# Depthwise convolution split into four 32-row matmul tiles, with compact taps and a new order of early PSUM jobs

A Trainium2 kernel in raw Bass, reviewed for correctness before it was run.

## The reference

~~~python
import numpy as np
import jax
import jax.numpy as jnp
def _softmax(x, axis=-1):
    return jax.nn.softmax(x, axis=axis)
def _gelu(x):
    return jax.nn.gelu(x, approximate=True)
def _silu(x):
    return jax.nn.silu(x)
def _sigmoid(x):
    return jax.nn.sigmoid(x)
def _layernorm(x, axis=-1, eps=1e-05):
    m = jnp.mean(x, axis=axis, keepdims=True)
    v = jnp.var(x, axis=axis, keepdims=True)
    return (x - m) / jnp.sqrt(v + eps)
def _scatter_add(tgt, idx, src, axis=0):
    return tgt.at[idx].add(src)
def _segment_sum(src, seg, n):
    return jax.ops.segment_sum(src, seg, n)
kernel_name = 'mk_conv_preact_d2_conv_nhwc256_r4_a4f553'
def setup_inputs(seed: int=0):
    np.random.seed(seed)
    _w = jnp.asarray
    def _rec_inputs():
        import jax
        import jax.numpy as jnp
        _gk = jax.random.key(seed)
        x = -0.000125 + 0.9999 * jax.random.normal(jax.random.fold_in(_gk, 1), (8, 32, 32, 64), jnp.float32)
        return x
    x = _rec_inputs()
    def _L0_conv_setup():
        import jax, jax.numpy as jnp
        import numpy as np
        B, H, W, C = (8, 32, 32, 64)
        K, DT, EPS = (5, 0.2, 0.001)
        LAM2 = 4.0
        def _dwconv(x, w):
            k = w.reshape(3, 3, 1, C)
            return jax.lax.conv_general_dilated(x, k, (1, 1), 'SAME', dimension_numbers=('NHWC', 'HWIO', 'NHWC'), feature_group_count=C)
        def _bn(x, gamma, beta, mean, var):
            return (x - mean) * jax.lax.rsqrt(var + EPS) * gamma + beta
        def _sobel(x):
            xp = jnp.pad(x, ((0, 0), (1, 1), (1, 1), (0, 0)), mode='reflect')
            top, mid, bot = (xp[:, :-2], xp[:, 1:-1], xp[:, 2:])
            gy = bot[:, :, :-2] + 2 * bot[:, :, 1:-1] + bot[:, :, 2:] - (top[:, :, :-2] + 2 * top[:, :, 1:-1] + top[:, :, 2:])
            gx = top[:, :, 2:] + 2 * mid[:, :, 2:] + bot[:, :, 2:] - (top[:, :, :-2] + 2 * mid[:, :, :-2] + bot[:, :, :-2])
            return (gy, gx)
        key = jax.random.key(seed)
        ks = jax.random.split(key, 6)
        f = jnp.float32
        d = {}
        d['s0'] = jax.random.normal(ks[0], (B, H, W, C), f)
        d['wg'] = jax.random.normal(ks[1], (3, 3, C), f) * 0.1
        d['wg1'] = jax.random.normal(ks[2], (3, 3, C), f) * 0.1
        for i, p in enumerate(['g', 'g1', 'out']):
            k4 = jax.random.split(ks[3 + i], 4)
            d[p + '_gamma'] = 1.0 + 0.1 * jax.random.normal(k4[0], (C,), f)
            d[p + '_beta'] = 0.1 * jax.random.normal(k4[1], (C,), f)
            d[p + '_mean'] = 0.1 * jax.random.normal(k4[2], (C,), f)
            d[p + '_var'] = 0.5 + jax.random.uniform(k4[3], (C,), f)
        return d
    _L0_conv_all = _L0_conv_setup()
    _L0_conv_in = {k: v for k, v in _L0_conv_all.items() if k in ('wg', 'wg1', 'g_gamma', 'g_beta', 'g_mean', 'g_var', 'g1_gamma', 'g1_beta', 'g1_mean', 'g1_var', 'out_gamma', 'out_beta', 'out_mean', 'out_var')}
    del _L0_conv_all
    def _L1_conv_setup():
        import jax, jax.numpy as jnp
        import numpy as np
        def _threshold(w):
            return 0.7 * jnp.mean(jnp.abs(w))
        def _compute_alpha(w):
            t = _threshold(w)
            kept = jnp.where(w > t, w, 0.0) + jnp.where(w < -t, w, 0.0)
            kept_abs = jnp.abs(kept)
            n = jnp.sum((kept_abs > 0).astype(w.dtype))
            return jnp.sum(kept_abs) / n
        def _ternary(w):
            t = _threshold(w)
            return jnp.sign(jnp.sign(w + t) + jnp.sign(w - t))
        key = jax.random.key(seed)
        k1, k2 = jax.random.split(key)
        x = jax.random.normal(k1, (16, 56, 56, 64), dtype=jnp.float32)
        W = jax.random.normal(k2, (3, 3, 64, 64), dtype=jnp.float32) * 0.02
        b = jnp.zeros((64,), dtype=jnp.float32)
        return {'x': x, 'W': W, 'b': b}
    _L1_conv_all = _L1_conv_setup()
    _L1_conv_in = {k: v for k, v in _L1_conv_all.items() if k in ('W', 'b')}
    del _L1_conv_all
    return {'x': x, 'L0_conv_wg': _L0_conv_in['wg'], 'L0_conv_wg1': _L0_conv_in['wg1'], 'L0_conv_g_gamma': _L0_conv_in['g_gamma'], 'L0_conv_g_beta': _L0_conv_in['g_beta'], 'L0_conv_g_mean': _L0_conv_in['g_mean'], 'L0_conv_g_var': _L0_conv_in['g_var'], 'L0_conv_g1_gamma': _L0_conv_in['g1_gamma'], 'L0_conv_g1_beta': _L0_conv_in['g1_beta'], 'L0_conv_g1_mean': _L0_conv_in['g1_mean'], 'L0_conv_g1_var': _L0_conv_in['g1_var'], 'L0_conv_out_gamma': _L0_conv_in['out_gamma'], 'L0_conv_out_beta': _L0_conv_in['out_beta'], 'L0_conv_out_mean': _L0_conv_in['out_mean'], 'L0_conv_out_var': _L0_conv_in['out_var'], 'L1_conv_W': _L1_conv_in['W'], 'L1_conv_b': _L1_conv_in['b']}
def reference(x, L0_conv_wg, L0_conv_wg1, L0_conv_g_gamma, L0_conv_g_beta, L0_conv_g_mean, L0_conv_g_var, L0_conv_g1_gamma, L0_conv_g1_beta, L0_conv_g1_mean, L0_conv_g1_var, L0_conv_out_gamma, L0_conv_out_beta, L0_conv_out_mean, L0_conv_out_var, L1_conv_W, L1_conv_b):
    import jax
    import jax.numpy as jnp
    def _L0_conv_ref(s0, wg, wg1, g_gamma, g_beta, g_mean, g_var, g1_gamma, g1_beta, g1_mean, g1_var, out_gamma, out_beta, out_mean, out_var):
        import jax, jax.numpy as jnp
        import numpy as np
        B, H, W, C = (8, 32, 32, 64)
        K, DT, EPS = (5, 0.2, 0.001)
        LAM2 = 4.0
        def _dwconv(x, w):
            k = w.reshape(3, 3, 1, C)
            return jax.lax.conv_general_dilated(x, k, (1, 1), 'SAME', dimension_numbers=('NHWC', 'HWIO', 'NHWC'), feature_group_count=C)
        def _bn(x, gamma, beta, mean, var):
            return (x - mean) * jax.lax.rsqrt(var + EPS) * gamma + beta
        def _sobel(x):
            xp = jnp.pad(x, ((0, 0), (1, 1), (1, 1), (0, 0)), mode='reflect')
            top, mid, bot = (xp[:, :-2], xp[:, 1:-1], xp[:, 2:])
            gy = bot[:, :, :-2] + 2 * bot[:, :, 1:-1] + bot[:, :, 2:] - (top[:, :, :-2] + 2 * top[:, :, 1:-1] + top[:, :, 2:])
            gx = top[:, :, 2:] + 2 * mid[:, :, 2:] + bot[:, :, 2:] - (top[:, :, :-2] + 2 * mid[:, :, :-2] + bot[:, :, :-2])
            return (gy, gx)
        fsrc = s0
        h = s0
        h0 = fsrc
        g = jax.nn.relu(_bn(_dwconv(h, wg), g_gamma, g_beta, g_mean, g_var))
        g1 = jax.nn.relu(_bn(_dwconv(h, wg1), g1_gamma, g1_beta, g1_mean, g1_var))
        gy, gx = _sobel(h)
        Dx = 1.0 / (gy * gy / LAM2 + 1.0)
        Dy = 1.0 / (gx * gx / LAM2 + 1.0)
        ux = 0.5 * (jnp.roll(g, 1, axis=2) - jnp.roll(g, -1, axis=2))
        vy = 0.5 * (jnp.roll(g1, 1, axis=3) - jnp.roll(g1, -1, axis=3))
        Ax, Ay = (g * DT, g1 * DT)
        Bx, By = (Dx * DT, Dy * DT)
        E = (ux + vy) * DT
        D = 1.0 / (1.0 + 2.0 * Bx + 2.0 * By)
        cm_x, cp_x = (-Ax + 2.0 * Bx, Ax + 2.0 * Bx)
        cm_y, cp_y = (-Ay + 2.0 * By, Ay + 2.0 * By)
        c0 = 1.0 - 2.0 * Bx - 2.0 * By
        for _ in range(K):
            prev = h
            h = D * (c0 * h0 - 2.0 * E * h + cm_x * jnp.roll(h, 1, axis=2) + cp_x * jnp.roll(h, -1, axis=2) + cm_y * jnp.roll(h, 1, axis=3) + cp_y * jnp.roll(h, -1, axis=3))
            h = h + D * (2.0 * DT) * fsrc
            h0 = prev
        return jax.nn.relu(_bn(h, out_gamma, out_beta, out_mean, out_var))
    def _L1_conv_ref(x, W, b):
        import jax, jax.numpy as jnp
        import numpy as np
        def _threshold(w):
            return 0.7 * jnp.mean(jnp.abs(w))
        def _compute_alpha(w):
            t = _threshold(w)
            kept = jnp.where(w > t, w, 0.0) + jnp.where(w < -t, w, 0.0)
            kept_abs = jnp.abs(kept)
            n = jnp.sum((kept_abs > 0).astype(w.dtype))
            return jnp.sum(kept_abs) / n
        def _ternary(w):
            t = _threshold(w)
            return jnp.sign(jnp.sign(w + t) + jnp.sign(w - t))
        alpha = _compute_alpha(W)
        w_q = alpha * _ternary(W)
        y = jax.lax.conv_general_dilated(x, w_q, window_strides=(1, 1), padding='SAME', dimension_numbers=('NHWC', 'HWIO', 'NHWC'))
        return jax.nn.relu(y + b)
    def _gn(v, G=32, eps=1e-05):
        B_, H_, W_, C_ = v.shape
        g = v.reshape(B_, H_, W_, G, C_ // G)
        m = jnp.mean(g, axis=(1, 2, 4), keepdims=True)
        s = jnp.var(g, axis=(1, 2, 4), keepdims=True)
        return ((g - m) / jnp.sqrt(s + eps)).reshape(v.shape)
    def _ln_c(v, eps=1e-06):
        m = jnp.mean(v, axis=-1, keepdims=True)
        s = jnp.var(v, axis=-1, keepdims=True)
        return (v - m) / jnp.sqrt(s + eps)
    def _ln_t(v, eps=1e-05):
        m = jnp.mean(v, axis=-1, keepdims=True)
        s = jnp.var(v, axis=-1, keepdims=True)
        return (v - m) / jnp.sqrt(s + eps)
    def _to_tokens(v):
        B_, H_, W_, C_ = v.shape
        return v.reshape(B_, H_ * W_, C_)
    def _from_tokens(t, like):
        return t.reshape(like.shape)
    x = x + _L0_conv_ref(_gn(x), L0_conv_wg, L0_conv_wg1, L0_conv_g_gamma, L0_conv_g_beta, L0_conv_g_mean, L0_conv_g_var, L0_conv_g1_gamma, L0_conv_g1_beta, L0_conv_g1_mean, L0_conv_g1_var, L0_conv_out_gamma, L0_conv_out_beta, L0_conv_out_mean, L0_conv_out_var)
    x = x + _L1_conv_ref(_gn(x), L1_conv_W, L1_conv_b)
    return x
_drawn_inputs = setup_inputs
def setup_inputs(seed=0):
    import zlib
    import numpy as np
    out = dict(_drawn_inputs(seed))
    spreads = {'L1_conv_b': (0.0, 0.1)}
    factors = {'L0_conv_g_gamma': 8.0,
     'L0_conv_g_beta': 3.87,
     'L0_conv_g_mean': 3.414,
     'L0_conv_g_var': 4.706,
     'L0_conv_g1_gamma': 8.0,
     'L0_conv_g1_beta': 3.509,
     'L0_conv_g1_mean': 3.016,
     'L0_conv_g1_var': 6.689}
    for name, (base, spread) in spreads.items():
        noise = np.random.default_rng([zlib.crc32(name.encode()), seed]).standard_normal(out[name].shape)
        drawn = base * np.exp(spread * noise) if base else spread * noise
        out[name] = jnp.asarray(drawn.astype(out[name].dtype))
    for name, factor in factors.items():
        out[name] = (out[name] * factor).astype(out[name].dtype)
    return out
~~~

## The kernel before

This version passed the check below.

Parts that the change does not touch are left out, as marked.

~~~python
from contextlib import ExitStack
from concourse import mybir
B, H, W, C = 8, 32, 32, 64
TILES = 2
BT = B // TILES
N = W * C
HALF = N // 2
BANK = 512
CP = 4
CG = C // CP
PITCH = C + 2
ROWS = W + 2
STEPS = 5
NORMS = 2 * CG + 2 * C
DT = 0.2
BN_EPS, GN1_EPS, GN2_EPS = 1e-3, 1e-5, 1e-5
GROUPS = 32
PER_GROUP = H * W * (C // GROUPS)
PAIRS = W // 2
HP = H + 2
NCOEF = 7
A0, AE, FS, AXM, AXP, AYM, AYP = 1, 3, 0, 6, 4, 2, 5
RING = 3
SLOTS = 4
ORDER = [(0, 0), (1, 0), (0, 1), (2, 0), (1, 1), (3, 0), (2, 1), (4, 0), (3, 1), (4, 1)]
S = 1.0 / (2.0 * DT)
FAR = 200
def job_table():
    early = [("mean_0", 0), ("var_0", 1), ("mean_1", 2), ("gy_0_0", 3), ("gy_0_1", 0), ("var_1", 1), ("t2_0_0", 2),
             ("t2_0_1", 3), ("gx_0_0", 0), ("gx_0_1", 1), ("cv_0_0", 2), ("wsum", 3), ("cv_0_1", 3), ("cv_0_2", 0),
             ("cv_0_3", 1), ("alpha", 0), ("t2_1_0", 2), ("t2_1_1", 3), ("cv_1_0", 1), ("cv_1_1", 2), ("gy_1_0", 0),
             ("gy_1_1", 3), ("gx_1_0", 0), ("gx_1_1", 3), ("cv_1_2", 1), ("cv_1_3", 2)]
    jobs = list(early)
    def halves(name, t):
        return [(f"{name}_{t}_{h}", 2 * t + h) for h in range(2)]
    for i, (k, t) in enumerate(ORDER):
        if i == 1:
            jobs += [("dv_1_0", 2)] + halves("nat_0", 0) + [("dv_1_1", 3)]
        elif i and ORDER[i - 1][0] < STEPS - 1:
            jobs += halves(f"nat_{ORDER[i - 1][0]}", ORDER[i - 1][1])
        if (k, t) == (STEPS - 2, 1):
            jobs += halves("tx", 0)
        if (k, t) == (STEPS - 1, 1):
            jobs += [("mean2_0", 0), ("var2_0", 1), ("tx_1_0", 0), ("tx_1_1", 1)]
        jobs += halves(f"acc_{k}", t)
    jobs += [("cf_0_0", 2), ("mean2_1", 0), ("var2_1", 1), ("cf_0_1", 3), ("tb_0_0", 0)]
    quarter_slot = (2, 3, 0, 1)
# ... lines 48 to 50 left out
def network(nc, x, wide_taps, norms, matrices, out_cols, conv_w, out):
    f32, f32r, i32 = mybir.dt.float32, mybir.dt.float32r, mybir.dt.int32
    ALU, ACT, AX = mybir.AluOpType, mybir.ActivationFunctionType, mybir.AxisListType
# ... lines 54 to 60 left out
    with ExitStack() as ctx:
        def sb(name, shape, dt=f32):
            return ctx.enter_context(nc.sbuf_tensor(name, shape, dt))
        def sem(name):
            return ctx.enter_context(nc.semaphore(name))
# ... lines 66 to 68 left out
        with ExitStack() as first_use:
            s_parts = [first_use.enter_context(nc.sbuf_tensor(n, [128, N], f32r)) for n in ("hi_s", "lo_s")]
        with ExitStack() as second_use:
            first_two = [second_use.enter_context(nc.sbuf_tensor(f"first_two{t}", [128, N], f32))
# ... lines 73 to 83 left out
        shift_hi = sb("shift_hi", [128, 2 * C], f32r)
        shift_rows = sb("shift_rows", [128, 2 * C], f32r)
        ones_r = sb("ones_r", [128, 128], f32r)
        outp = sb("outp", [128, 5])
        outw = sb("outw", [128, 4])
        gsum = sb("gsum", [128, TILES, 5, GROUPS])
        rs_in = sb("rs_in", [128, NORMS])
        rs_ln = sb("rs_ln", [128, NORMS])
        rs_y = sb("rs_y", [128, NORMS])
        rs_t = sb("rs_t", [128, NORMS])
        wred = sb("wred", [128, 8])
        stats = sb("stats", [128, BT, 2, 6])
        mv = sb("mv", [128, TILES, BT, 2])
        minus1 = sb("minus1", [128, 1])
        gn2 = sb("gn2", [128, TILES, 6, BT])
        psum = ctx.enter_context(nc.psum_tensor("psum", [128, SLOTS, HALF], f32))
        x_in = [ring[:, t, :] for t in range(TILES)]
        square = ring[:, 2, :]
        taps_m = coef[:, 1, 0:6, :].rearrange("p a n -> p (a n)")\
            .rearrange("p (g y v n) -> p g y v n", g=CG, y=3, v=2)
        wl = coef[:, 1, 6, 0:9 * C]
        wabs = coef[:, 1, 6, 9 * C:18 * C]
        wtern = coef[:, 1, 6, 18 * C:27 * C]
        sT = [state[:, t, 1, :, :].rearrange("p r q -> p (r q)")[:, 0:CG * BT * HP]
              .rearrange("p (g r) -> p g r", g=CG) for t in range(TILES)]
        s_grouped = [ring[:, 0, :], ring[:, 1, :]]
        y_first = [coef[:, t, 4, :] for t in range(TILES)]
        gN = [coef[:, t, 6, :] for t in range(TILES)]
        g1N = [ring[:, 0, :], first_two[1][:, :]]
        def h_at(t, k, dw=0, dc=0, w0=0, w1=W):
            return state[:, t, k % 2, 1 + dw + w0:1 + dw + w1, 1 + dc:1 + dc + C]
        def turned(t, k, h):
            flat = state[:, t, k % 2, :, :].rearrange("p r q -> p (r q)")
            first = (0, ROWS * PITCH - HALF)[h]
            return flat[:, first:first + HALF]
        def wc(ap):
            return ap.rearrange("p (w c) -> p w c", c=C)
# ... lines 121 to 131 left out
        def by_rows(ap, t, i):
            first = PAIRS // out_parts[t] + 1
            return ap.rearrange("p (j r) -> p j r", j=PAIRS + 1)[:, slice(0, first) if i == 0 else slice(first, None)]
        def slot_ap(name):
            return psum[:, slot_of[name], :]
        taps_in = [sem(f"taps_in{q}") for q in range(4)]
# ... lines 138 to 167 left out
        def wait_job(eng, name):
            eng.wait_ge(pe_job, job_no[name] + 1)
        def wait_reader(eng, name):
            eng.wait_ge(slot_free[slot_of[name]], uses_before[name] + 1)
# ... lines 172 to 210 left out
        def _(pool):
            nc.gpsimd.memset(minus1[:, :], -1.0).then_inc(den_const, 1)
            nc.gpsimd.memset(ones[:, :], 1.0).then_inc(ones_ready, 1)
            nc.gpsimd.memset(shift_rows[:, :].bitcast(f32), 0.0).then_inc(zero_ready, 1)
            for t in range(TILES):
                for first in (0, (HP - 1) * BT):
                    nc.gpsimd.memset(sT[t][:, :, first:first + BT], 0.0).then_inc(s_pads, 1)
            nc.gpsimd.memset(dense_m[:, :, :, :].bitcast(f32), 0.0).then_inc(zero_ready, 1)
            for k, t in ORDER:
# ... lines 220 to 225 left out
            for half_of in (hi, lo):
                rows = half_of[:, :].bitcast(f32).rearrange("p (j r) -> p j r", j=PAIRS + 1)
                for first in (0, (HP - 1) * BT):
                    nc.gpsimd.memset(rows[:, :, first:first + BT], 0.0).then_inc(pads_ready, 1)
            for t in range(TILES):
                wait_job(pool, f"acc_{STEPS - 1}_{t}_1")
# ... lines 232 to 238 left out
        def _(act):
            steps, asked = [0], [0]
            def then(ins):
                steps[0] += 1
                ins.then_inc(act_step, 1)
                act.wait_ge(act_step, steps[0])
            def copy(dst, src, func=ACT.Copy, **kw):
                return nc.scalar.activation(dst, src, func, **kw)
            def rsqrt_first(p, n):
                asked[0] += 1
                act.wait_ge(rs_asked, asked[0])
                then(copy(rs_ln[0:p, 0:n], rs_in[0:p, 0:n], ACT.Ln))
                copy(rs_y[0:p, 0:n], rs_ln[0:p, 0:n], ACT.Exp, scale=-0.5).then_inc(rs_given, 1)
            def square_of(t):
                act.wait_ge(xm_ready, t + 1)
                copy(wc(square), h_at(t, 0), ACT.Square).then_inc(sq_ready, 1)
            def wrap(t, k, done):
                s = state[:, t, k % 2, :, :]
                copy(s[:, 0, 1:1 + C], s[:, W, 1:1 + C]).then_inc(done, 1)
                copy(s[:, W + 1, 1:1 + C], s[:, 1, 1:1 + C]).then_inc(done, 1)
                copy(s[:, 1:1 + W, 0:1], s[:, 1:1 + W, C:C + 1]).then_inc(done, 1)
                copy(s[:, 1:1 + W, C + 1:C + 2], s[:, 1:1 + W, 1:2]).then_inc(done, 1)
            def split_hi(t):
                act.wait_ge(s_ready, t + 1)
                wait_job(act, "gx_0_1")
                copy(wc(s_parts[0][:, :]), h_at(t, 0)).then_inc(s_hi, 1)
            def reorder(t):
                act.wait_ge(s_ready, t + 1)
                copy(s_grouped[t].rearrange("p (g a w) -> p w a g", a=CP, w=W),
                     h_at(t, 0).rearrange("p w (a g) -> p w a g", g=CG)).then_inc(s_reordered, 1)
            def to_depthwise(t, h):
                name = f"t2_{t}_{h}"
                wait_job(act, name)
                groups = slice(h * (CG // 2), (h + 1) * (CG // 2))
                frees(copy(sT[t][:, groups, BT:BT + 128], slot_ap(name).rearrange("p (g r) -> p g r", r=128)), name)
            def scale_taps(groups):
                act.wait_ge(scales_ready, 1)
                for cg in groups:
                    act.wait_ge(taps_in[cg // 4], 16)
                    for conv in range(2):
                        taps = taps_m[:, cg, :, conv, :]
                        copy(taps, taps, ACT.Identity, scale=scales[:, conv, cg:cg + 1]).then_inc(taps_ready, 1)
            def sobel_square(t, g, h):
                name = f"{('gy', 'gx')[g]}_{t}_{h}"
                wait_job(act, name)
                frees(copy(half(coef[:, t, g, :], h), slot_ap(name), ACT.Square, scale=0.5 * S ** 0.5), name)
            def to_natural(t, q):
                name = f"cv_{t}_{q}"
                wait_job(act, name)
                if t:
                    wait_job(act, "gx_1_1")
                src = slot_ap(name).rearrange("p (g v a w) -> p v w a g", v=2, a=CP, w=W)
                for v, g in enumerate((gN, g1N)):
                    dst = g[t].rearrange("p (w a g) -> p w a g", a=CP, g=CG)[:, :, :, 4 * q:4 * q + 4]
                    ins = copy(dst, src[:, v], ACT.Relu)
                frees(ins, name)
            def reciprocal_first(t):
                act.wait_ge(u_ready, t + 1)
                act.wait_ge(den_const, 1)
                if t:
                    wait_job(act, "cv_1_3")
                then(copy(y_first[t], coef[:, t, 2, :], ACT.Ln, bias=minus1[:, 0:1]))
                copy(y_first[t], y_first[t], ACT.Exp, scale=-1.0).then_inc(y_ready, 1)
            def d_of(t):
                act.wait_ge(sb_ready, t + 1)
                copy(coef[:, t, 0, :], coef[:, t, 2, :], bias=1.0).then_inc(d_ready, 1)
                copy(coef[:, t, A0, :], coef[:, t, 2, :], scale=2.0, bias=1.0).then_inc(d_ready, 1)
            act.dma_start(bn[:, :, :].rearrange("p k n -> p (k n)"), norms).then_inc(bn_in, 16)
            act.dma_start(mats[:, :, :].rearrange("p m n -> p (m n)"), matrices).then_inc(mats_in, 16)
            nc.scalar.preload_act_table_set("natural_log_exp_and_others")
            rsqrt_first(128, NORMS)
            act.wait_ge(ones_ready, 1)
            copy(ones_r[:, :], ones[:, :]).then_inc(ones_r_ready, 1)
            act.wait_ge(mats_in, 16)
            for i, (m, scale) in enumerate(((smooth, 1.0), (smooth, -1.0), (diff, 1.0), (diff, 2.0))):
                copy(sobel_m[:, i, :], m, scale=scale).then_inc(sobel_m_ready, 1)
            square_of(0)
            rsqrt_first(128, GROUPS)
            scale_taps(range(0, 4))
            reorder(0)
            scale_taps(range(4, 6))
            sobel_square(0, 0, 0)
            square_of(1)
            sobel_square(0, 0, 1)
            to_depthwise(0, 0)
            to_depthwise(0, 1)
            rsqrt_first(128, GROUPS)
            sobel_square(0, 1, 0)
            sobel_square(0, 1, 1)
            scale_taps(range(6, 8))
            act.wait_ge(wl_in, 32)
            copy(wabs, wl, ACT.Abs, accum_out=wred[:, 0:1]).then_inc(wabs_ready, 1)
            split_hi(1)
            scale_taps(range(8, 12))
            reciprocal_first(0)
            scale_taps(range(12, 16))
            reorder(1)
            to_natural(0, 0)
            to_natural(0, 1)
            wrap(0, 0, s_halo)
            d_of(0)
            to_natural(0, 2)
            to_natural(0, 3)
            to_depthwise(1, 0)
            to_depthwise(1, 1)
            wrap(1, 0, s_halo)
            act.wait_ge(tern_ready, 1)
            act.wait_ge(zero_ready, 2)
            tern = wtern.rearrange("p (y x o) -> p y x o", y=3, x=3)
            for b, k, m, dx in ((0, 0, 0, 0), (0, 1, 0, 1), (0, 1, 1, 0), (1, 0, 0, 2), (1, 0, 1, 1), (1, 1, 1, 2)):
                copy(dense_m[64 * k:64 * k + 64, b, :, 64 * m:64 * m + 64], tern[64 * k:64 * k + 64, :, dx, :])\
                    .then_inc(dense_m_ready, 1)
            for g in range(2):
                for h in range(2):
                    sobel_square(1, g, h)
            act.wait_ge(dense_m_ready, 6)
            to_natural(1, 0)
            wait_reader(act, "gx_1_0")
            wait_reader(act, "gx_1_1")
            copy(coef[:, 1, 2, :], coef[:, 1, 1, :], bias=(1.0 + 2 * DT) * S).then_inc(shifted_ready, 1)
            to_natural(1, 1)
            to_natural(1, 2)
            to_natural(1, 3)
            reciprocal_first(1)
            rsqrt_first(128, 1)
            def relu_bn_out(t, h):
                name = f"acc_{STEPS - 1}_{t}_{h}"
                wait_job(act, name)
                frees(copy(half(coef[:, t, 0, :], h), slot_ap(name), ACT.Relu, scale=outw[:, 2:3],
                           bias=outw[:, 3:4]), name)
            def normalise(t):
                act.wait_ge(norm_ready, t + 1)
                x1 = coef[:, t, 2, :].rearrange("p (j h b) -> p j h b", b=BT, h=H)
                to = odd_pairs(t).rearrange("p (j h b) -> p j h b", b=BT, h=H)
                for b in range(BT - 1):
                    copy(to[0:64, 1:, :, b], x1[64:128, :, :, b], ACT.Identity, scale=gn2[64:128, t, 3, b:b + 1],
                         bias=gn2[64:128, t, 4, b:b + 1]).then_inc(xn_ready, 1)
            def upper_half(t):
                act.wait_ge(pads_ready, 4)
# ... lines 378 to 380 left out
                for h in range(2):
                    if t:
                        wait_job(act, f"cf_0_{h}")
                    copy(by_rows(hi[:, :], t, h)[:, :, BT:BT + 128], by_rows(odd_pairs(t), t, h)).then_inc(xh_ready, 1)
            def relu_dense(t, h):
                act.wait_ge(alpha_ready, 1)
                name = f"cf_{t}_{h}"
                wait_job(act, name)
# ... lines 389 to 437 left out
        def _(dve):
            steps, asked = [0], [0]
            V = nc.vector
# ... lines 441 to 452 left out
            def stt(out_ap, in0, scalar, in1, op0, op1):
                return V.scalar_tensor_tensor(out=out_ap, in0=in0, scalar=scalar, in1=in1, op0=op0, op1=op1)
            def leave(name):
                frees(V.memset(wred[:, 6:7], 0.0), name)
            def ask_rsqrt(ask):
                asked[0] += 1
                signal(ask, rs_asked, asked[0])
            def rsqrt(p, n, dst, ask=None):
                if ask is not None:
                    ask_rsqrt(ask)
# ... lines 463 to 515 left out
            dve.wait_ge(zero_ready, 1)
            V.tensor_copy(shift_rows[0:1, :], shift[0:1, :]).then_inc(shift_ready, 1)
            signal(V.tensor_copy(shift_hi[32:33, :], shift[32:33, :]), shift_hi_ready, 1)
            V.tensor_tensor(shift_rows[32:33, :], shift[32:33, :], shift_hi[32:33, :].bitcast(f32), ALU.subtract)\
# ... lines 520 to 529 left out
            def ternary():
                wait_job(dve, "wsum")
                ins = V.tensor_scalar(wred[:, 1:2], slot_ap("wsum")[:, 0:1], 1.0 / (2 * 9 * C * C), 0.7, ALU.mult,
                                      ALU.mult)
                frees(ins, "wsum")
                wait_reader(dve, "wsum")
                then(V.tensor_scalar(wred[:, 2:3], wred[:, 1:2], -1.0, None, ALU.mult))
                then(V.tensor_scalar(wtern, wabs, wred[:, 1:2], None, ALU.is_gt))
# ... lines 538 to 542 left out
            def denominator(t):
# ... lines 544 to 548 left out
                else:
                    dve.wait_ge(shifted_ready, 1)
                signal(stt(coef[:, t, 2, :], coef[:, t, 0, :], (1.0 + 2 * DT) * S, coef[:, t, 2, :], ALU.add,
                           ALU.mult), u_ready, t + 1)
            def newton(t):
                c = [coef[:, t, i, :] for i in range(NCOEF)]
                dve.wait_ge(y_ready, t + 1)
                if t:
                    wait_job(dve, "cv_1_3")
                then(stt(c[3], c[2], -1.0, y_first[t], ALU.add, ALU.mult))
                then(stt(c[3], c[3], -2.0, y_first[t], ALU.add, ALU.mult))
# ... lines 560 to 564 left out
            def divergence(t):
                for q in range(4):
                    wait_reader(dve, f"cv_{t}_{q}")
                g, g1, e, e1 = wc(gN[t]), wc(g1N[t]), wc(coef[:, t, 3, :]), wc(coef[:, t, 2, :])
                V.tensor_tensor(e[:, 1:W - 1, :], g[:, 0:W - 2, :], g[:, 2:W, :], ALU.subtract)
# ... lines 570 to 586 left out
            def over_channels(t):
                dve.wait_ge(d_ready, 2 * t + 2)
                for q in range(4):
                    wait_reader(dve, f"cv_{t}_{q}")
                then(V.tensor_tensor(coef[:, t, AYM, :], g1N[t], coef[:, t, 0, :], ALU.mult))
                then(V.tensor_tensor(coef[:, t, AYP, :], coef[:, t, AYM, :], coef[:, t, 5, :], ALU.subtract))
# ... lines 593 to 598 left out
            def first_source(t):
                dve.wait_ge(source_ready, t + 1)
                wait_job(dve, "gx_1_1")
                stt(wc(first_two[t][:, :]), wc(coef[:, t, FS, :]), (2.0 + 2 * DT) / (2 * DT), h_at(t, 0), ALU.mult,
                    ALU.subtract).then_inc(first_two_ready, 1)
# ... lines 604 to 615 left out
            def multiply(t, k, a, dw, dc):
                slot = made[0] % RING
                if made[0] == 0:
                    wait_job(dve, "t2_1_1")
                if made[0] >= RING:
                    wait_summed(made[0] - RING + 1)
# ... lines 622 to 668 left out
            def step(k, t, then_do=()):
# ... lines 670 to 677 left out
                    dve.wait_ge(s_halo, 4 * (t + 1))
                else:
                    dve.wait_ge(halo_ready, 4 * states_through(k - 1, t))
                for i, (a, dw, dc) in enumerate(((AYM, 0, -1), (AYP, 0, 1), (AXM, -1, 0), (AXP, 1, 0), (AE, 0, 0))):
                    multiply(t, k, a, dw, dc)
                    then(i)
                if k and k + 1 < STEPS and kept(k + 1, t):
                    dve.wait_ge(kept_free[t], k)
                    V.tensor_tensor(wc(first_two[t][:, :]), wc(coef[:, t, A0, :]), h_at(t, k), ALU.mult)\
                        .then_inc(kept_made[t], 1)
            denominator(0)
            ternary()
            split_lo(1)
            newton(0)
            diffusivities(0)
            divergence(0)
            channels_made = over_channels(0)
            g_made = scaled_g(0)
            channels_made()
            g_made()
            source(0)
            wait_job(dve, "alpha")
            then(V.reciprocal(wred[:, 5:6], slot_ap("alpha")[:, 1:2]))
            ins = V.tensor_tensor(wred[:, 7:8], slot_ap("alpha")[:, 0:1], wred[:, 5:6], ALU.mult)
            ins.then_inc(alpha_ready, 1)
            dve.wait_ge(alpha_ready, 1)
            leave("alpha")
            columns_made = plus_columns(0)
            dve.wait_ge(outp_in, 16 * 10)
            ask_rsqrt(V.tensor_scalar(rs_in[:, 0:1], outp[:, 3:4], BN_EPS, None, ALU.add))
            columns_made()
            columns_made = minus_columns(0)
            first_source(0)
            denominator(1)
            columns_made()
            step(0, 0)
            newton(1)
            diffusivities(1)
            rsqrt(128, 1, outw[:, 0:1])
            then(V.tensor_tensor(outw[:, 2:3], outw[:, 0:1], outp[:, 0:1], ALU.mult))
            then(V.tensor_tensor(outw[:, 1:2], outw[:, 2:3], outp[:, 2:3], ALU.mult))
            signal(V.tensor_tensor(outw[:, 3:4], outp[:, 1:2], outw[:, 1:2], ALU.subtract), outw_ready, 1)
# ... lines 720 to 748 left out
        def _(pe):
            mm = nc.tensor.matmul
            def take(name):
                if uses_before[name]:
                    pe.wait_ge(slot_free[slot_of[name]], uses_before[name])
                return slot_ap(name)
            def small(name, n, lhsT, rhs):
                mm(take(name)[:, 0:n], lhsT, rhs, start=True, stop=True).then_inc(pe_job, 1)
            def turns(name, blocks):
                dst = take(name)
                for j, src in enumerate(blocks):
                    ins = nc.tensor.transpose(dst[:, j * 128:j * 128 + 128], src, ident)
                ins.then_inc(pe_job, 1)
            def to_depthwise(t, h):
                pe.wait_ge(s_reordered, t + 1)
                turns(f"t2_{t}_{h}", [half(s_grouped[t], h)[:, j * 128:j * 128 + 128] for j in range(CG // 2)])
            def sobel(t, g, h):
                pe.wait_ge(s_lo, t + 1)
                name = f"{('gy', 'gx')[g]}_{t}_{h}"
                dst = take(name)
                taps_w = ((0, 3), (1, 2), (-1, 2)) if g == 0 else ((1, 0), (-1, 1))
                for bank in range(2):
                    w0 = (2 * h + bank) * (BANK // C)
                    pieces = []
                    for dw, m in taps_w:
                        lo_w, hi_w = w0 + dw, w0 + BANK // C + dw
                        if lo_w < 0:
                            pieces += [(1, 0, 7, m), (0, 1, 1, m)]
                        elif hi_w > W:
                            pieces += [(0, lo_w, 7, m), (7, W - 2, 1, m)]
                        else:
                            pieces.append((0, lo_w, 8, m))
                    if pieces[0][2] < 8:
                        pieces.sort(key=lambda piece: -piece[2])
                    last = len(pieces) - 1
                    for i, (to, frm, count, m) in enumerate(pieces):
                        for part in s_parts:
                            ins = mm(dst[:, bank * BANK + to * C:bank * BANK + (to + count) * C],
                                     sobel_m[:, m, :], part[:, frm * C:(frm + count) * C],
                                     start=(i == 0 and part is s_parts[0]), stop=(i == last and part is s_parts[1]),
                                     skip_group_check=True)
                ins.then_inc(pe_job, 1)
            def depthwise(t, q):
                name = f"cv_{t}_{q}"
                pe.wait_ge(taps_ready, 8 * (q + 1))
                pe.wait_ge(shift_ready, 2)
                pe.wait_ge(ones_r_ready, 1)
                pe.wait_ge(s_pads, 2 * TILES)
                wait_reader(pe, f"t2_{t}_{q // 2}")
                dst = take(name)
                for bank in range(2):
                    first = 4 * q + 2 * bank
                    columns = shift_rows[:, 2 * CP * first:2 * CP * (first + 2)].unsqueeze(2)\
                        .broadcast_to([128, 4 * CP, W])
                    mm(dst[:, bank * BANK:(bank + 1) * BANK], ones_r[:, :], columns, start=True, stop=False,
                       skip_group_check=True)
                    for j in range(2):
                        cg = first + j
                        to = dst[:, (2 * bank + j) * 256:(2 * bank + j + 1) * 256]
                        for dy in range(3):
                            ins = mm(to, sT[t][:, cg, dy * BT:dy * BT + 128],
                                     taps_m[:, cg, dy, :, :].rearrange("p v n -> p (v n)"),
                                     start=False, stop=(dy == 2), skip_group_check=True)
                ins.then_inc(pe_job, 1)
            def divergence(t, h):
                for q in range(4):
                    wait_reader(pe, f"cv_{t}_{q}")
                g, g1, rows = wc(gN[t]), wc(g1N[t]), BANK // C
                dst = take(f"dv_{t}_{h}")
                for bank in range(2):
                    w0 = (2 * h + bank) * rows
                    to = dst[:, bank * BANK:(bank + 1) * BANK].rearrange("p (w c) -> p w c", c=C)
                    pieces = []
                    for dw, m in ((-1, ident), (1, minus_ident)):
                        if w0 + dw < 0:
                            pieces += [(to[:, 1:, :], g[:, 0:rows - 1, :], m),
                                       (to[:, 0:1, :], g[:, W - 1:W, :], m)]
                        elif w0 + dw + rows > W:
                            pieces += [(to[:, 0:rows - 1, :], g[:, w0 + 1:W, :], m),
                                       (to[:, rows - 1:, :], g[:, 0:1, :], m)]
                        else:
                            pieces.insert(0, (to, g[:, w0 + dw:w0 + dw + rows, :], m))
                    wide = g1[:, w0:w0 + rows, :]
                    pieces += [(to[:, :, 1:], wide[:, :, 0:C - 1], ident),
# ... lines 833 to 835 left out
                    for i, (out_ap, src, m) in enumerate(pieces):
                        ins = mm(out_ap, m, src, start=(i == 0), stop=(i == len(pieces) - 1),
                                 skip_group_check=True)
                ins.then_inc(pe_job, 1)
            summed = [0]
            def add_turned(t, k, src, first, last=False):
                for j in range(PAIRS):
                    name = f"acc_{k}_{t}_{j // 8}"
# ... lines 844 to 846 left out
                    if last and j % 8 == 7:
                        ins.then_inc(pe_job, 1)
                return ins
            def add_source(t, k):
                for h in range(2):
                    take(f"acc_{k}_{t}_{h}")
                if k > 1 and not kept(k, t):
                    pe.wait_ge(source_ready, t + 1)
                    add_turned(t, k, coef[:, t, FS, :], True)
                    return
                if k < 2:
                    pe.wait_ge(first_two_ready, t + 1)
                else:
                    pe.wait_ge(kept_full[t], 16 * (k - 1))
                ins = add_turned(t, k, first_two[t][:, :], True)
                if k:
                    ins.then_inc(kept_free[t], 1)
            def add_products(t, k, between=()):
                count = products_of(k, t)
                for i in range(count):
                    pe.wait_ge(product, summed[0] + 1)
                    ins = add_turned(t, k, ring[:, summed[0] % RING, :], False, i == count - 1)
                    summed[0] += 1
# ... lines 870 to 874 left out
            def back_to_natural(k, t):
                for h in range(2):
                    wait_reader(pe, f"acc_{k}_{t}_{h}")
                    src = turned(t, k + 1, h)
                    turns(f"nat_{k}_{t}_{h}", [src[:, j * 128:j * 128 + 128] for j in range(8)])
            def paired(t, name, src, h):
                turns(f"{name}_{t}_{h}", [src[:, 2 * j:2 * j + 2, :] for j in range(h * 8, h * 8 + 8)])
            def x_paired(t):
                pe.wait_ge(x_again[t], 16)
                for h in range(2):
                    paired(t, "tx", wc(coef[:, t, 1, :]), h)
            def group_mean2(t):
                pe.wait_ge(mv_ready, t + 1)
                small(f"mean2_{t}", BT, pairavg, mv[:, t, :, 0])
            def group_var2(t):
                pe.wait_ge(q_ready, t + 1)
                small(f"var2_{t}", BT, pairavg, gn2[:, t, 2, :])
            def dense(t, i, first=0, last=None):
                banks = 4 // out_parts[t]
                pe.wait_ge(xl_ready, 2 * t + 1 + (i > 0))
                dst = take(f"cf_{t}_{i}") if first == 0 else slot_ap(f"cf_{t}_{i}")
                for bank in range(banks):
# ... lines 897 to 905 left out
                if last is None:
                    ins.then_inc(pe_job, 1)
            def out_natural(t, i):
                pe.wait_ge(sum_ready, out_parts[0] * t + i + 1)
                src = part(coef[:, t, 3, :], t, i)
                turns(f"tb_{t}_{i}", [src[:, j * 128:j * 128 + 128] for j in range(16 // out_parts[t])])
            pe.wait_ge(mats_in, 16)
            def group_mean(t):
                pe.wait_ge(xsum_ready, 2 * t + 2)
                mm(take(f"mean_{t}")[:, 0:GROUPS], blockm, gsum[:, t, 0, :], start=True, stop=False)
                mm(slot_ap(f"mean_{t}")[:, 0:GROUPS], blockm, gsum[:, t, 4, :], start=False, stop=True).then_inc(pe_job, 1)
            group_mean(0)
            pe.wait_ge(vsum_ready, 1)
            small("var_0", GROUPS, blockm, gsum[:, 0, 2, :])
            group_mean(1)
            pe.wait_ge(sobel_m_ready, 4)
            sobel(0, 0, 0)
            sobel(0, 0, 1)
            pe.wait_ge(vsum_ready, 2)
            small("var_1", GROUPS, blockm, gsum[:, 1, 2, :])
            to_depthwise(0, 0)
            to_depthwise(0, 1)
            sobel(0, 1, 0)
            sobel(0, 1, 1)
            depthwise(0, 0)
            pe.wait_ge(ones_ready, 1)
            pe.wait_ge(wabs_ready, 1)
            small("wsum", 1, ones[:, :], wred[:, 0:1])
            depthwise(0, 1)
            depthwise(0, 2)
            depthwise(0, 3)
            pe.wait_ge(kept_ready, 1)
            small("alpha", 2, ones[:, :], wred[:, 3:5])
            to_depthwise(1, 0)
            to_depthwise(1, 1)
            depthwise(1, 0)
            depthwise(1, 1)
            for g in range(2):
                for h in range(2):
                    sobel(1, g, h)
            depthwise(1, 2)
            depthwise(1, 3)
            last = None
            for k, t in ORDER:
                if last == ORDER[0]:
                    divergence(1, 0)
                    back_to_natural(*last)
                    divergence(1, 1)
                    add_source(t, k)
                elif last and last[0] < STEPS - 1 and last[1] != t:
                    add_source(t, k)
                    back_to_natural(*last)
                elif last and last[0] < STEPS - 1:
                    back_to_natural(*last)
                    add_source(t, k)
                else:
                    add_source(t, k)
# ... lines 963 to 969 left out
                last = (k, t)
            pe.wait_ge(dense_m_ready, 6)
            dense(0, 0)
            group_mean2(1)
            dense(0, 1, 0, 4)
            group_var2(1)
            dense(0, 1, 4)
            out_natural(0, 0)
            dense(1, 0)
            dense(1, 1)
            out_natural(0, 1)
            dense(1, 2)
            out_natural(1, 0)
            dense(1, 3)
            for q in range(1, 4):
                out_natural(1, q)
    return nc
_NAMES = ["x", "L0_conv_out_gamma", "L0_conv_out_beta", "L0_conv_out_mean", "L0_conv_out_var", "L1_conv_b", "L1_conv_W"]
_CONVS = ("L0_conv_g", "L0_conv_g1")
def banded(np, taps):
    wide = np.zeros((CG, CP, W, 3, 2, CP, W), taps[0].dtype)
    for v, wg in enumerate(taps):
        for dx in range(3):
            for w_out in range(W):
                w_in = w_out + dx - 1
                if 0 <= w_in < W:
                    for a in range(CP):
                        wide[:, a, w_in, :, v, a, w_out] = wg[:, dx, a * CG:(a + 1) * CG].T
    return np.ascontiguousarray(wide.reshape(4, 4, 128, 3 * 2 * 128).transpose(0, 2, 1, 3)).reshape(4, 128, -1)
def norm_layout(np, rows):
    own = np.stack([np.repeat(r.reshape(CP, CG), W, axis=0) for r in rows], axis=1).reshape(128, 2 * CG)
    by_group = np.stack([r.reshape(CP, CG).T for r in rows], axis=1).reshape(1, 2 * C)
    return np.concatenate([own, np.repeat(by_group, 128, axis=0)], axis=1)
def matrix_layout(np, dtype):
    eye = np.eye(H)
    up, down = np.eye(H, k=-1), np.eye(H, k=1)
    smooth = 2 * eye + up + down
    smooth[1, 0] = smooth[H - 2, H - 1] = 2
    diff = up - down
    diff[:, 0] = diff[:, H - 1] = 0
    four = np.eye(BT)
    channel = np.arange(128) % C // 2
    pairs = np.where(channel[:, None] == channel[None, :], 0.25, 0.0)
    mats = [np.eye(128), np.kron(np.ones((H, H)), four), np.kron(smooth, four), np.kron(diff, four), -np.eye(128), pairs]
    return np.ascontiguousarray(np.stack(mats, axis=1).reshape(128, -1).astype(dtype))
def kernel(**inputs):
    import numpy as _np
# ... lines 1017 to 1021 left out
    for name in _NAMES:
        a = _np.ascontiguousarray(inputs[name])
        arrays[f"in_{name}"] = a
        ap[name] = nc.dram_tensor(f"in_{name}", a.shape, _mybir.dt.from_np(a.dtype), kind="ExternalInput").ap()
# ... lines 1026 to 1029 left out
    for name, a in laid.items():
        arrays[f"in_{name}"] = a
        ap[name] = nc.dram_tensor(f"in_{name}", a.shape, _mybir.dt.from_np(a.dtype), kind="ExternalInput").ap()
    out = nc.dram_tensor("out", (B, H, W, C), _mybir.dt.float32, kind="ExternalOutput").ap()
# ... lines 1034 to 1038 left out
~~~

## The change

The depthwise stage stops multiplying by block-diagonal 128×128 band matrices. It uses four 32-row matmuls, one per channel block `a`, each accumulating into its own PSUM bank so that the row tiles can run side by side. The taps shrink to a quarter and move into `coef[:, 1, 3:5, :]`. This frees planes 0 to 2, so the second tile's Sobel squares and shifted denominator term can run before its depthwise convolutions. Slots, the evacuation layout in `to_natural` and the place of the `alpha` reduction are rearranged to match.

~~~diff
--- before.py
+++ after.py
@@ -26,11 +26,11 @@
 S = 1.0 / (2.0 * DT)
 FAR = 200
 def job_table():
     early = [("mean_0", 0), ("var_0", 1), ("mean_1", 2), ("gy_0_0", 3), ("gy_0_1", 0), ("var_1", 1), ("t2_0_0", 2),
-             ("t2_0_1", 3), ("gx_0_0", 0), ("gx_0_1", 1), ("cv_0_0", 2), ("wsum", 3), ("cv_0_1", 3), ("cv_0_2", 0),
-             ("cv_0_3", 1), ("alpha", 0), ("t2_1_0", 2), ("t2_1_1", 3), ("cv_1_0", 1), ("cv_1_1", 2), ("gy_1_0", 0),
-             ("gy_1_1", 3), ("gx_1_0", 0), ("gx_1_1", 3), ("cv_1_2", 1), ("cv_1_3", 2)]
+             ("t2_0_1", 3), ("gx_0_0", 0), ("gx_0_1", 1), ("cv_0_0", 2), ("cv_0_1", 3), ("wsum", 0), ("cv_0_2", 0),
+             ("cv_0_3", 1), ("alpha", 2), ("gy_1_0", 3), ("gy_1_1", 2), ("gx_1_0", 3), ("gx_1_1", 2), ("t2_1_0", 0),
+             ("t2_1_1", 1), ("cv_1_0", 2), ("cv_1_1", 3), ("cv_1_2", 2), ("cv_1_3", 3)]
     jobs = list(early)
     def halves(name, t):
         return [(f"{name}_{t}_{h}", 2 * t + h) for h in range(2)]
     for i, (k, t) in enumerate(ORDER):
@@ -98,9 +98,9 @@
         gn2 = sb("gn2", [128, TILES, 6, BT])
         psum = ctx.enter_context(nc.psum_tensor("psum", [128, SLOTS, HALF], f32))
         x_in = [ring[:, t, :] for t in range(TILES)]
         square = ring[:, 2, :]
-        taps_m = coef[:, 1, 0:6, :].rearrange("p a n -> p (a n)")\
+        taps_m = coef[:, 1, 3:5, :].rearrange("p a n -> p (a n)")[:, 0:CG * 6 * W]\
             .rearrange("p (g y v n) -> p g y v n", g=CG, y=3, v=2)
         wl = coef[:, 1, 6, 0:9 * C]
         wabs = coef[:, 1, 6, 9 * C:18 * C]
         wtern = coef[:, 1, 6, 18 * C:27 * C]
@@ -286,11 +286,12 @@
                 name = f"cv_{t}_{q}"
                 wait_job(act, name)
                 if t:
                     wait_job(act, "gx_1_1")
-                src = slot_ap(name).rearrange("p (g v a w) -> p v w a g", v=2, a=CP, w=W)
+                src = slot_ap(name).rearrange("p (a g v w) -> p v w a g", a=2, v=2, w=W)
+                rows, groups = slice(2 * (q % 2), 2 * (q % 2) + 2), slice(8 * (q // 2), 8 * (q // 2) + 8)
                 for v, g in enumerate((gN, g1N)):
-                    dst = g[t].rearrange("p (w a g) -> p w a g", a=CP, g=CG)[:, :, :, 4 * q:4 * q + 4]
+                    dst = g[t].rearrange("p (w a g) -> p w a g", a=CP, g=CG)[:, :, rows, groups]
                     ins = copy(dst, src[:, v], ACT.Relu)
                 frees(ins, name)
             def reciprocal_first(t):
                 act.wait_ge(u_ready, t + 1)
@@ -335,31 +336,27 @@
             reorder(1)
             to_natural(0, 0)
             to_natural(0, 1)
             wrap(0, 0, s_halo)
-            d_of(0)
             to_natural(0, 2)
             to_natural(0, 3)
+            d_of(0)
+            for g in range(2):
+                for h in range(2):
+                    sobel_square(1, g, h)
             to_depthwise(1, 0)
             to_depthwise(1, 1)
+            copy(coef[:, 1, 2, :], coef[:, 1, 1, :], bias=(1.0 + 2 * DT) * S).then_inc(shifted_ready, 1)
             wrap(1, 0, s_halo)
             act.wait_ge(tern_ready, 1)
             act.wait_ge(zero_ready, 2)
             tern = wtern.rearrange("p (y x o) -> p y x o", y=3, x=3)
             for b, k, m, dx in ((0, 0, 0, 0), (0, 1, 0, 1), (0, 1, 1, 0), (1, 0, 0, 2), (1, 0, 1, 1), (1, 1, 1, 2)):
                 copy(dense_m[64 * k:64 * k + 64, b, :, 64 * m:64 * m + 64], tern[64 * k:64 * k + 64, :, dx, :])\
                     .then_inc(dense_m_ready, 1)
-            for g in range(2):
-                for h in range(2):
-                    sobel_square(1, g, h)
             act.wait_ge(dense_m_ready, 6)
-            to_natural(1, 0)
-            wait_reader(act, "gx_1_0")
-            wait_reader(act, "gx_1_1")
-            copy(coef[:, 1, 2, :], coef[:, 1, 1, :], bias=(1.0 + 2 * DT) * S).then_inc(shifted_ready, 1)
-            to_natural(1, 1)
-            to_natural(1, 2)
-            to_natural(1, 3)
+            for q in range(4):
+                to_natural(1, q)
             reciprocal_first(1)
             rsqrt_first(128, 1)
             def relu_bn_out(t, h):
                 name = f"acc_{STEPS - 1}_{t}_{h}"
@@ -689,20 +686,20 @@
             ternary()
             split_lo(1)
             newton(0)
             diffusivities(0)
+            wait_job(dve, "alpha")
+            then(V.reciprocal(wred[:, 5:6], slot_ap("alpha")[:, 1:2]))
+            ins = V.tensor_tensor(wred[:, 7:8], slot_ap("alpha")[:, 0:1], wred[:, 5:6], ALU.mult)
+            ins.then_inc(alpha_ready, 1)
+            dve.wait_ge(alpha_ready, 1)
+            leave("alpha")
             divergence(0)
             channels_made = over_channels(0)
             g_made = scaled_g(0)
             channels_made()
             g_made()
             source(0)
-            wait_job(dve, "alpha")
-            then(V.reciprocal(wred[:, 5:6], slot_ap("alpha")[:, 1:2]))
-            ins = V.tensor_tensor(wred[:, 7:8], slot_ap("alpha")[:, 0:1], wred[:, 5:6], ALU.mult)
-            ins.then_inc(alpha_ready, 1)
-            dve.wait_ge(alpha_ready, 1)
-            leave("alpha")
             columns_made = plus_columns(0)
             dve.wait_ge(outp_in, 16 * 10)
             ask_rsqrt(V.tensor_scalar(rs_in[:, 0:1], outp[:, 3:4], BN_EPS, None, ALU.add))
             columns_made()
@@ -787,30 +784,28 @@
                                      sobel_m[:, m, :], part[:, frm * C:(frm + count) * C],
                                      start=(i == 0 and part is s_parts[0]), stop=(i == last and part is s_parts[1]),
                                      skip_group_check=True)
                 ins.then_inc(pe_job, 1)
-            def depthwise(t, q):
-                name = f"cv_{t}_{q}"
-                pe.wait_ge(taps_ready, 8 * (q + 1))
+            def depthwise(t, h):
+                pe.wait_ge(taps_ready, 16 * (h + 1))
                 pe.wait_ge(shift_ready, 2)
                 pe.wait_ge(ones_r_ready, 1)
                 pe.wait_ge(s_pads, 2 * TILES)
-                wait_reader(pe, f"t2_{t}_{q // 2}")
-                dst = take(name)
-                for bank in range(2):
-                    first = 4 * q + 2 * bank
-                    columns = shift_rows[:, 2 * CP * first:2 * CP * (first + 2)].unsqueeze(2)\
-                        .broadcast_to([128, 4 * CP, W])
-                    mm(dst[:, bank * BANK:(bank + 1) * BANK], ones_r[:, :], columns, start=True, stop=False,
-                       skip_group_check=True)
-                    for j in range(2):
-                        cg = first + j
-                        to = dst[:, (2 * bank + j) * 256:(2 * bank + j + 1) * 256]
-                        for dy in range(3):
-                            ins = mm(to, sT[t][:, cg, dy * BT:dy * BT + 128],
-                                     taps_m[:, cg, dy, :, :].rearrange("p v n -> p (v n)"),
+                wait_reader(pe, f"t2_{t}_{h}")
+                banks = [take(f"cv_{t}_{2 * h + a // 2}")[:, (a % 2) * BANK:(a % 2 + 1) * BANK] for a in range(CP)]
+                shifts = shift_rows[:, :].rearrange("p (g v a) -> p g v a", v=2, a=CP)
+                for a in range(CP):
+                    columns = shifts[:, 8 * h:8 * h + 8, :, a].unsqueeze(3).broadcast_to([128, 8, 2, W])
+                    mm(banks[a], ones_r[:, :], columns, start=True, stop=False, skip_group_check=True)
+                for j in range(8):
+                    for dy in range(3):
+                        for a in range(CP):
+                            p = slice(W * a, W * a + W)
+                            ins = mm(banks[a][:, j * 2 * W:(j + 1) * 2 * W], sT[t][p, 8 * h + j, dy * BT:dy * BT + 128],
+                                     taps_m[p, 8 * h + j, dy, :, :].rearrange("p v n -> p (v n)"),
                                      start=False, stop=(dy == 2), skip_group_check=True)
-                ins.then_inc(pe_job, 1)
+                            if (j, dy) == (7, 2) and a % 2:
+                                ins.then_inc(pe_job, 1)
             def divergence(t, h):
                 for q in range(4):
                     wait_reader(pe, f"cv_{t}_{q}")
                 g, g1, rows = wc(gN[t]), wc(g1N[t]), BANK // C
@@ -931,21 +926,17 @@
             pe.wait_ge(ones_ready, 1)
             pe.wait_ge(wabs_ready, 1)
             small("wsum", 1, ones[:, :], wred[:, 0:1])
             depthwise(0, 1)
-            depthwise(0, 2)
-            depthwise(0, 3)
             pe.wait_ge(kept_ready, 1)
             small("alpha", 2, ones[:, :], wred[:, 3:5])
+            for g in range(2):
+                for h in range(2):
+                    sobel(1, g, h)
             to_depthwise(1, 0)
             to_depthwise(1, 1)
             depthwise(1, 0)
             depthwise(1, 1)
-            for g in range(2):
-                for h in range(2):
-                    sobel(1, g, h)
-            depthwise(1, 2)
-            depthwise(1, 3)
             last = None
             for k, t in ORDER:
                 if last == ORDER[0]:
                     divergence(1, 0)
@@ -986,17 +977,17 @@
     return nc
 _NAMES = ["x", "L0_conv_out_gamma", "L0_conv_out_beta", "L0_conv_out_mean", "L0_conv_out_var", "L1_conv_b", "L1_conv_W"]
 _CONVS = ("L0_conv_g", "L0_conv_g1")
 def banded(np, taps):
-    wide = np.zeros((CG, CP, W, 3, 2, CP, W), taps[0].dtype)
+    wide = np.zeros((CG, CP, W, 3, 2, W), taps[0].dtype)
     for v, wg in enumerate(taps):
         for dx in range(3):
             for w_out in range(W):
                 w_in = w_out + dx - 1
                 if 0 <= w_in < W:
                     for a in range(CP):
-                        wide[:, a, w_in, :, v, a, w_out] = wg[:, dx, a * CG:(a + 1) * CG].T
-    return np.ascontiguousarray(wide.reshape(4, 4, 128, 3 * 2 * 128).transpose(0, 2, 1, 3)).reshape(4, 128, -1)
+                        wide[:, a, w_in, :, v, w_out] = wg[:, dx, a * CG:(a + 1) * CG].T
+    return np.ascontiguousarray(wide.reshape(4, 4, 128, 3 * 2 * W).transpose(0, 2, 1, 3)).reshape(4, 128, -1)
 def norm_layout(np, rows):
     own = np.stack([np.repeat(r.reshape(CP, CG), W, axis=0) for r in rows], axis=1).reshape(128, 2 * CG)
     by_group = np.stack([r.reshape(CP, CG).T for r in rows], axis=1).reshape(1, 2 * C)
     return np.concatenate([own, np.repeat(by_group, 128, axis=0)], axis=1)
~~~

## The check

The check is the build for the chip, then a run in the instruction-level simulator with its race detector on. The run must end, and the outputs must be finite and agree with the reference within bounds. The ways it can end:

A. it passes
B. a data race: two accesses to the same memory (SBUF, PSUM or DRAM) that nothing orders, a PSUM bank conflict among them
C. a semaphore race: a wait that different increments can meet, or an increment or clear that is not ordered with a wait and can change what the wait sees
D. deadlock or hang: instructions wait on each other for ever, whether the build finds the cycle, the simulator stops, or the run times out
E. NaN or inf turns up in an output or on the way
F. wrong values: finite, but they differ from the reference by more than the check allows
G. a read of memory that was never written or still holds another tile's data, or an access out of bounds
H. the build refuses the kernel: no space, an operand or instruction that the hardware rules do not allow, or a check of the builder such as low-precision accumulation
I. the chip stops the program with an error

## The review, before the run

**PE order against the job table.** PE now issues cv_0_0, cv_0_1, wsum, cv_0_2, cv_0_3, alpha, gy_1_0, gy_1_1, gx_1_0, gx_1_1, t2_1_0, t2_1_1, then cv_1_0 to cv_1_3. The new table lists the same order. `if (j, dy) == (7, 2) and a % 2` gives two `pe_job` increments per call, after banks 0–1 and after banks 2–3. Matmuls complete in order, so each increment covers its slot.

**Slots.**
- Slot 0: mean_0, gy_0_1, gx_0_0, wsum, cv_0_2, t2_1_0.
- Slot 1: var_0, var_1, gx_0_1, cv_0_3, t2_1_1.
- Slot 2: mean_1, t2_0_0, cv_0_0, alpha, gy_1_1, gx_1_1, cv_1_0, cv_1_2.
- Slot 3: gy_0_0, t2_0_1, cv_0_1, gy_1_0, gx_1_0, cv_1_1, cv_1_3.

Every `take` waits for its predecessors, and calling it twice per slot is harmless.

**Deadlock.** `alpha` needs cv_0_0 freed, and ACT does that without DVE progress past `denominator(0)` and the earlier normalisation. gy_1_1 needs `leave("alpha")`, which is why DVE's alpha block moved ahead of `divergence(0)`. cv_1_2 and cv_1_3 need `to_natural(1, 0)` and `to_natural(1, 1)`, which need no later DVE work. No cycle was found.

**Taps.** 16·6·32 = 3072 elements fill plane 3 and half of plane 4, inside the old region. `newton(1)` and `reciprocal_first(1)` wait for cv_1_3 before writing planes 3 and 4. The Sobel squares and the shifted copy use planes 0–2, now clear of taps. `taps_ready` gives 2 per group, so 16·(h+1) is right.

**Layout.** Each bank is (g8, v2, w32). The `p (a g v w)` view, `rows` and `groups` agree with q = 2h + a//2. The shift columns use (g v a), matching `norm_layout`. `banded` keeps row 32a + w_in. Numerics are unchanged.

**Row tiles.** Start partitions are 0, 32, 64 and 96, with one bank per tile. The Trainium skill's TensorE page allows these positions, and its PSUM page forbids only different row tiles sharing a bank. The builder accepting fp32 at partition 96 is a small residual risk.

**Moved `d_of(0)`.** It reads `coef[:, 0, 2, :]` and now follows `to_natural(0, 3)`. DVE's `divergence(0)` names that plane `e1` and opens with waits on the cv_0 readers only. Those waits used to cover `d_of(0)` through ACT order and no longer do. Whether a `d_ready` wait precedes the `e1` write is in omitted lines. `over_channels` has its own `d_ready` wait.

**Least trusted place: the shifted copy on ACT.** `sobel_square(1, 1, h)` writes both halves of `coef[:, 1, 1, :]`. After the two `to_depthwise(1, …)` calls, `copy(coef[:, 1, 2, :], coef[:, 1, 1, :], bias=...)` reads the whole plane. The old code put `wait_reader(act, "gx_1_0")` and `wait_reader(act, "gx_1_1")` directly before this copy. Both are gone.

The remaining waits do not replace them:
- The needed values are slot 3 ≥ 5 (gx_1_0 freed) and slot 2 ≥ 6 (gx_1_1 freed).
- ACT waits for t2_1_0 and t2_1_1. PE got there after slot 0 ≥ 5, slot 1 ≥ 4, slot 3 ≥ 4 and slot 2 ≥ 5.
- Those last two prove only that gy_1_0 and gy_1_1 were evacuated. The gx frees are first demanded by cv_1_0 and cv_1_1, and ACT waits on those jobs only after the copy.

So a same-engine read after write has no semaphore behind it. Program order on ACT orders starts, not completion of the earlier write. The rest of the kernel treats this as a hazard: `then(...)` between Ln and Exp, `wait_reader(dve, "wsum")` before `wred[:, 1:2]` is read, and `act.wait_ge(dense_m_ready, 6)` even for a write after read. The old copy waited although `to_natural(1, 0)` stood in between, so two intervening activations are weak comfort. The values would probably come out right in an in-order run, but the race detector should report the pair.

A 14%, B 71%, C 2%, D 3%, E 1%, F 3%, G 1%, H 4%, I 1%

Forecast: B

## The result

The version failed with a data race.

~~~text
RaceCondition: Single-core race (core 0)
READ(coef) without proper synchronization with prior op WRITE(coef) which is Activation instruction #76, but this READ is only synchronized with Activation instructions through #75.
Prior Instruction I-263 : ACT Activation wait:S[pe_job]>=19 out=[dt.float32@coef_set+16384:[[28672, 128], [1, 1024]]] in=[dt.float32@psum_set+3072:[[4096, 128], [1, 1024]], 0, 0.7905694150420949, 0] func=ActivationFunctionType.Square  update:S[slot_free3]++1
Current Instruction I-270 : ACT Activation out=[dt.float32@coef_set+18432:[[28672, 128], [1, 2048]]] in=[dt.float32@coef_set+16384:[[28672, 128], [1, 2048]], 3.5, 1, 0] func=ActivationFunctionType.Copy  update:S[shifted_ready]++1
~~~

## The repair

A later version passed the same check. Against the failing version:

~~~diff
--- before.py
+++ after.py
@@ -339,18 +339,20 @@
             wrap(0, 0, s_halo)
             to_natural(0, 2)
             to_natural(0, 3)
             d_of(0)
             for g in range(2):
                 for h in range(2):
                     sobel_square(1, g, h)
             to_depthwise(1, 0)
             to_depthwise(1, 1)
+            wait_reader(act, "gx_1_0")
+            wait_reader(act, "gx_1_1")
             copy(coef[:, 1, 2, :], coef[:, 1, 1, :], bias=(1.0 + 2 * DT) * S).then_inc(shifted_ready, 1)
             wrap(1, 0, s_halo)
             act.wait_ge(tern_ready, 1)
             act.wait_ge(zero_ready, 2)
             tern = wtern.rearrange("p (y x o) -> p y x o", y=3, x=3)
             for b, k, m, dx in ((0, 0, 0, 0), (0, 1, 0, 1), (0, 1, 1, 0), (1, 0, 0, 2), (1, 0, 1, 1), (1, 1, 1, 2)):
                 copy(dense_m[64 * k:64 * k + 64, b, :, 64 * m:64 * m + 64], tern[64 * k:64 * k + 64, :, dx, :])\
                     .then_inc(dense_m_ready, 1)
             act.wait_ge(dense_m_ready, 6)
~~~

## Why

**The two instructions.** `wait_job` waits for `job_no[name] + 1`. Counting the new table from `mean_0` as 0, `gx_1_0` is job 18, so `pe_job>=19` marks I-263 as `sobel_square(1, 1, 0)`. The addresses agree:
- `psum_set+3072` is slot 3, since a slot holds 1024 elements.
- `coef_set+16384` is 7·2048 for the second tile plus 2048, the first half of `coef[:, 1, 1, :]`.

I-270 reads all 2048 elements of that plane and writes at 18432, plane 2. Its constant 3.5 is `(1.0 + 2 * DT) * S` = 1.4·2.5. It is the line `copy(coef[:, 1, 2, :], coef[:, 1, 1, :], bias=(1.0 + 2 * DT) * S).then_inc(shifted_ready, 1)`.

**The fault.** The change moved this copy forward, behind `to_depthwise(1, 1)`. It also deleted the two lines that stood directly before it, `wait_reader(act, "gx_1_0")` and `wait_reader(act, "gx_1_1")`. Writer and reader are both on ACT, and program order alone is not accepted as proof that the earlier write has finished. A wait or an explicit drain must show ACT that the writer has completed.

**Why the waits that remain stop one short.** I-263 announces its end only through `slot_free3`, as the fifth free of slot 3, after `gy_0_0`, `t2_0_1`, `cv_0_1` and `gy_1_0`. Between I-263 and the copy ACT waits for three PE jobs: `gx_1_1`, `t2_1_0` and `t2_1_1`.
- Before `gx_1_0`, PE waited for slot 3 ≥ 4, which proves that `gy_1_0` was evacuated.
- Before `gx_1_1`, PE waited for slot 2 ≥ 5, which proves that `gy_1_1` was evacuated.
- Before `t2_1_0` and `t2_1_1`, PE waited for slot 0 ≥ 5 and slot 1 ≥ 4. Neither involves a `gx_1` square.

The latest ACT instruction proved complete is therefore the `gy_1_1` square, which directly precedes the `gx_1_0` square on ACT. That fits "only synchronized with Activation instructions through #75" against a writer numbered #76, if the numbers follow ACT's order. The first PE jobs that demand the missing frees are `cv_1_0` (slot 2 ≥ 6) and `cv_1_1` (slot 3 ≥ 5). ACT waits for those jobs only after the copy.

**The repair.** It puts the two waits back directly before the copy at its new place:
- `wait_reader(act, "gx_1_0")` waits for `slot_free[3]` ≥ 5, which is the increment of I-263.
- `wait_reader(act, "gx_1_1")` waits for `slot_free[2]` ≥ 6, which covers the square that fills the other half of the plane.

Both increments hang on the Square activations themselves. The copy now starts only after both writes are done, so this is a cure and not a silencing of the check. It cannot block for ever, because both frees come from activations issued earlier on ACT and PE already required the older frees of those slots.

**What has nothing to do with it.** The repair leaves the row-tiled `depthwise`, the compact `taps_m` and `banded`, the new view in `to_natural`, the job table, the moved `alpha` block and the later `d_of(0)` as they were. The check then passed, so none of these needed a change.

**Not settled.** The message names only the `gx_1_0` pair. By the same count the `gx_1_1` write was unordered too, but no run shows a report for it. Whether either wait alone would pass was not run.

## On a chip

Nothing shown settles whether this pair would go wrong on a chip. The Trainium skill's "VectorE: DVE Perf Modes" page reports stale reads between consecutive same-engine instructions without a semaphore, including one ScalarE accumulator case. It also says that one intervening instruction removed the fault on VectorE, and the code has at least two other activations between each Square and the copy, so harm may be unlikely, but the page gives no such result for intervening ScalarE activations, and it is not excluded.

## The review in hindsight

The review named the fault, the line and the letter. The deciding step was to ask what each remaining wait proves instead of accepting that some wait was there. It counted the frees that PE had demanded before `t2_1_1` and concluded: "Those last two prove only that gy_1_0 and gy_1_1 were evacuated." That fits the boundary the tool drew between #75 and #76.

It also compared the copy with its old neighbourhood, saw that both `wait_reader` lines had gone with the move, and noticed that the old code kept them even with `to_natural(1, 0)` in between. That kept it from excusing the pair because other activations stood between them.

Its second suspicion, the later `d_of(0)` against the `e1` write, was left open on omitted lines. The repaired version keeps that move and passes, so it caused no failure of the check. The same holds for its small doubt about fp32 operands at partition 96.

## What to carry to other kernels

When an instruction is moved, carry along the waits that stood directly before it, or show which other wait now proves the same completion. On ACT and VectorE, treat a read after a write on the same engine as needing a semaphore wait or an explicit drain, even with other instructions in between. To judge an indirect wait, count which increment the other engine had really demanded by then: here three PE jobs lay between writer and reader, and what they proved still ended one instruction short of the reported write.
